# A change to a kernel

A Trainium2 kernel in raw Bass. Each change is traced through the code before it is run; then its result is given, and at the end why.

## The inputs

From the reference program:

~~~python
kernel_name = 'mk_seq_postln_d1_jaxref_r8_3568e0'
~~~

The reference program's inputs, by name, type and shape:

~~~text
L0_attn_x: float32 [2, 1024, 128]
L0_attn_Wq: float32 [128, 128]
L0_attn_bq: float32 [128]
L0_attn_Wk: float32 [128, 128]
L0_attn_bk: float32 [128]
L0_attn_Wv: float32 [128, 128]
L0_attn_bv: float32 [128]
L0_attn_Wo: float32 [128, 128]
L0_attn_bo: float32 [128]
L0_attn_Wpk: float32 [128, 128]
L0_attn_bpk: float32 [128]
L0_attn_Wpq: float32 [128, 128]
L0_attn_bpq: float32 [128]
L0_attn_rel_emb: float32 [128, 128]
L0_ffn_W1: float32 [8, 128, 256]
L0_ffn_b1: float32 [8, 256]
L0_ffn_W3: float32 [8, 128, 256]
L0_ffn_b3: float32 [8, 256]
L0_ffn_W2: float32 [8, 256, 128]
L0_ffn_b2: float32 [8, 128]
L0_ffn_Wg: float32 [128, 8]
L0_ffn_bg: float32 [8]
L0_ffn_Wf: float32 [128, 128]
L0_ffn_bf: float32 [128]
~~~

## The kernel

This version passes the check below. Parts that the changes do not touch are left out, as marked.

~~~python
import concourse.bass as bass
from concourse import mybir
from contextlib import ExitStack
F32 = mybir.dt.float32
BF16 = mybir.dt.bfloat16
ALU = mybir.AluOpType
ACT = mybir.ActivationFunctionType
AX_X = mybir.AxisListType.X
B, T, D = 2, 1024, 128
H, DK = 16, 8
P = 128
NT = T // P
UNITS = B * H
S = 128
HALF = S // 2
ROWS = 48
NEAR = 3 * P
QH = 512
SCALE = 1.0 / 24.0 ** 0.5
# ... lines 20 to 26 stand in the diff
    pool.wait_ge(sem, done + 1)
    nc.gpsimd.affine_select(out=mask[:], in_=mask[:], compare_op=ALU.is_ge, fill=0.0, base=0,
                            pattern=[[-DK, H]], channel_multiplier=1).then_inc(sem, 1)
    pool.wait_ge(sem, done + 2)
    nc.gpsimd.affine_select(out=mask[:], in_=mask[:], compare_op=ALU.is_ge, fill=0.0, base=DK - 1,
                            pattern=[[DK, H]], channel_multiplier=-1).then_inc(sem, 1)
    pool.wait_ge(sem, done + 3)
def prologue(nc, a, scr, keep):
    ctx = ExitStack()
    with ctx:
        def sb(name, shape, dt=F32):
# ... lines 38 to 44 stand in the diff
        bv_row = sb("bv_row", [P, D])
        bo_row = sb("bo_row", [P, D])
        xT = sb("xT", [P, B * T])
        wT = sb("wT", [P, 5, D])
# ... lines 49 to 55 stand in the diff
        posrest = sb("posrest", [P, 2 * S])
# ... lines 57 to 63 stand in the diff
        hmask = sb("hmask", [P, H])
        ps = [ctx.enter_context(nc.psum_tensor(f"pp{i}", [P, QH], F32)) for i in range(8)]
        x_in, w_in, b_in = sem("x_in"), sem("w_in"), sem("b_in")
# ... lines 67 to 77 stand in the diff
            xv = a["L0_attn_x"].rearrange("b (t p) d -> p (b t) d", p=P)
            for g in range(4):
                sp.dma_start(x_sb[:, 4 * g:4 * g + 4, :], xv[:, 4 * g:4 * g + 4, :]).then_inc(x_in, 16)
# ... lines 81 to 118 stand in the diff
        def _(pool):
            nc.gpsimd.memset(turn[:], 0.0).then_inc(turned, 1)
            pool.wait_ge(turned, 1)
            nc.gpsimd.affine_select(out=turn[:], in_=turn[:], compare_op=ALU.not_equal, fill=1.0,
                                    base=-S, pattern=[[1, S]], channel_multiplier=1).then_inc(turned, 1)
            pool.wait_ge(turned, 2)
            nc.gpsimd.affine_select(out=turn[:], in_=turn[:], compare_op=ALU.not_equal, fill=1.0,
                                    base=0, pattern=[[1, S]], channel_multiplier=1).then_inc(turned, 1)
            nc.gpsimd.memset(keep["ident"][:], 0.0).then_inc(masks, 1)
            pool.wait_ge(masks, 1)
# ... lines 129 to 134 stand in the diff
            nc.gpsimd.affine_select(out=keep["identb"][:], in_=keep["identb"][:], compare_op=ALU.not_equal, fill=1.0,
                                    base=0, pattern=[[-1, P]], channel_multiplier=1).then_inc(masks, 1)
            nc.gpsimd.memset(keep["cmask"][:], 1.0).then_inc(masks, 1)
            pool.wait_ge(masks, 7)
            nc.gpsimd.affine_select(out=keep["cmask"][:], in_=keep["cmask"][:], compare_op=ALU.is_ge, fill=0.0,
                                    base=-S, pattern=[[1, S]], channel_multiplier=1).then_inc(masks, 1)
            nc.gpsimd.memset(keep["pmask"][:], 1.0).then_inc(masks, 1)
            pool.wait_ge(masks, 9)
            for half, bound in ((0, HALF), (1, HALF + S)):
                m = keep["pmask"][half * HALF:(half + 1) * HALF, :]
                nc.gpsimd.affine_select(out=m, in_=m, compare_op=ALU.is_ge, fill=0.0,
# ... lines 146 to 154 stand in the diff
        def _(pe):
            pe.wait_ge(ident_ready, 1)
            step = 0
            def bank():
                if step >= 8:
                    pe.wait_ge(copied, step - 7)
                return ps[step % 8]
            for g in range(4):
# ... lines 163 to 166 left out
                last.then_inc(pe_bank, 1)
# ... lines 168 to 170 left out
            for g in range(2):
                o = bank()
                for i in range(4):
                    src = rel_sb[:] if g == 1 and i >= 2 else w_sb[:, 4 * g + i, :]
                    perm = turn[:] if g == 1 and i == 3 else keep["ident"][:]
                    last = nc.tensor.transpose(o[:, i * P:(i + 1) * P], src, perm)
                last.then_inc(pe_bank, 1)
                step += 1
            for which in range(2):
                for g in range(4):
                    o = bank()
                    if which == 0:
                        pe.wait_ge(copied, 6)
                    nc.tensor.matmul(o[:], wT[:, which, :], xT[:, g * QH:(g + 1) * QH], start=True, stop=True)\
                        .then_inc(pe_bank, 1)
                    step += 1
            o = bank()
            nc.tensor.matmul(o[:, 0:S], wT[:, 3, :], relT[:, 0, :], start=True, stop=True)
            nc.tensor.matmul(o[:, S:2 * S], wT[:, 4, :], relT[:, 1, :], start=True, stop=True).then_inc(pe_bank, 1)
            step += 1
            for g in range(4):
                o = bank()
                for i in range(4):
                    last = nc.tensor.matmul(o[:, i * P:(i + 1) * P], xT[:, (4 * g + i) * P:(4 * g + i + 1) * P],
# ... lines 195 to 201 stand in the diff
                nc.tensor.matmul(o[32:64, :], ends[:, 1, :], qk[:, 1, g * QH:(g + 1) * QH], start=True, stop=True)\
# ... lines 203 to 214 stand in the diff
                    nc.scalar.activation(xT[:, step * QH:(step + 1) * QH], o[:], ACT.Copy).then_inc(copied, 1)
                elif step == 4:
                    nc.scalar.activation(wT[:, 0:4, :].rearrange("p a b -> p (a b)"), o[:], ACT.Copy).then_inc(copied, 1)
# ... lines 218 to 224 stand in the diff
                                         bias=bias[:, which:which + 1]).then_inc(copied, 1)
                elif step == 14:
                    nc.scalar.activation(pos[:, 0, :], o[:, 0:S], ACT.Identity, bias=bias[:, 2:3])
                    nc.scalar.activation(pos[:, 1, :], o[:, S:2 * S], ACT.Identity, bias=bias[:, 3:4]).then_inc(copied, 1)
# ... lines 229 to 234 stand in the diff
            def step(ins):
# ... lines 236 to 275 stand in the diff
        def sb(name, shape, dt=F32):
            return ctx.enter_context(nc.sbuf_tensor(name, shape, dt))
# ... lines 278 to 293 stand in the diff
        pvs = [sb(f"pvs{i}", [P, QH]) for i in range(2)]
        csum = sb("csum", [P, 4, DK + 1])
        crec = sb("crec", [P, 4])
        nat = [ctx.enter_context(nc.psum_tensor(f"nat{i}", [P, T], F32)) for i in range(2)]
        tps = [ctx.enter_context(nc.psum_tensor(f"tps{i}", [P, QH], F32)) for i in range(2)]
# ... lines 299 to 306 stand in the diff
        fix_done, rel_done = sem("fix_done"), sem("rel_done")
        skew_out = [sem(f"skew_out{i}") for i in range(2)]
        skew_in = [sem(f"skew_in{i}") for i in range(2)]
        nat_done, near_done, far_done = sem("nat_done"), sem("near_done"), sem("far_done")
        m_step, m_done, mT_done, m_rows = sem("m_step"), sem("m_done"), sem("mT_done"), sem("m_rows")
# ... lines 312 to 318 stand in the diff
            lo, hi = near_cols(t)
            return [(i + 1, c0, c1) for i, (c0, c1) in enumerate(((0, lo), (hi, T))) if c1 > c0]
        FAR = [sum(len(far_pieces(t)) for t in range(n)) for n in range(NT + 1)]
        def slots():
            return range(-SLOTS_BEFORE, UNITS + SLOTS_AFTER)
# ... lines 324 to 368 stand in the diff
                        sp.wait_ge(pv_done, 4 * (u - 3))
                    sp.dma_start(vst[u % 4][:].rearrange("p t n -> p (t n)"), scr["v"][u]).then_inc(v_in[u % 4], 16)
                    i = u % 2
                    ring = i * 2 * NT * P * 2 * S
                    if u >= 2:
                        sp.wait_ge(skew_in[i], 32 * (u // 2))
                    for kind in range(2):
                        sp.wait_ge(rel_done, 2 * u + kind + 1)
                        dst = bass.AP(scr["ring"], ring + kind * NT * P * 2 * S, [[2 * S, P], [P * 2 * S, NT], [1, S]])
                        sp.dma_start(dst, raw[i][:, kind, :, :]).then_inc(skew_out[kind], 16)
# ... lines 379 to 395 stand in the diff
                    continue
                r = raw[u % 2]
                for kind in range(2):
                    pool.wait_ge(raw_copied, 4 * u + 2 * kind + 2)
                    if 2 * u + kind >= 1:
                        pool.wait_ge(rel_done, 2 * u + kind)
                    mask, col = ((keep["cmask"], S - 1), (keep["pmask"], 0))[kind]
                    for t in range(NT):
                        last = nc.gpsimd.tensor_scalar(fix[:, t, :], mask[:], r[:, kind, t, col:col + 1], 0.0,
                                                       ALU.mult, ALU.add)
                    last.then_inc(fix_done, 1)
                    pool.wait_ge(fix_done, 2 * u + kind + 1)
# ... lines 408 to 417 stand in the diff
                    pe.wait_ge(far_done, FAR[NT] * ((n - 2) // NT) + FAR[(n - 2) % NT + 1])
                o, q, k = nat[t % 2], qst[u % 4], kst[u % 4]
                pk = skew[u % 2][:, 1]
                edge = min(t * P + HALF, T)
                jobs = []
                for side, c0, c1 in ((0, 0, edge), (1, edge, T)):
                    for b0 in (0, QH):
                        l, r = max(c0, b0), min(c1, b0 + QH)
                        if r > l:
                            jobs.append((b0, l, lambda st_, l=l, r=r, side=side: nc.tensor.matmul(
# ... lines 428 to 440 left out
            def transposed(u, n):
                half, kt = n // NT, n % NT
# ... lines 443 to 448 left out
                first, last = True, None
                n0, n1 = max(h0, (kt - 1) * P), min(h1, kt * P + P + HALF)
                for side, c0, c1 in ((1, h0, min(h1, (kt - 1) * P)), (0, max(h0, kt * P + P + HALF), h1)):
                    if c1 > c0:
                        last = nc.tensor.matmul(o[:, c0 - h0:c1 - h0], k[0:T_ROWS, side, kt * P:(kt + 1) * P],
                                                q[0:T_ROWS, c0:c1], start=first, stop=False, skip_group_check=True)
                        first = False
                if n1 > n0:
                    last = nc.tensor.matmul(o[:, n0 - h0:n1 - h0], k[M_ROW:T_ROWS, 0, kt * P:(kt + 1) * P],
                                            q[M_ROW:T_ROWS, n0:n1], start=first, stop=False, skip_group_check=True)
                    first = False
                    for qt, p1, x0 in ((kt - 1, P, 2 * P), (kt, P, P), (kt + 1, HALF, 0)):
                        c = qt * P
                        if h0 <= c < h1 and 0 <= qt < NT:
                            last = nc.tensor.matmul(o[:, c - h0:c - h0 + p1], G[0:p1, qt, x0:x0 + P],
                                                    ident[0:p1, 0:p1], start=False, stop=True,
                                                    is_transpose=True, skip_group_check=True)
                last.then_inc(t_done, 1)
            for s in slots():
# ... lines 468 to 480 stand in the diff
                    u, tiles = t_tiles(s, t)
                    if tiles and tiles[0] == 0:
                        pe.wait_ge(m_rows, u + 1)
                    for n in tiles:
                        transposed(u, n)
                    if t in PV_AT:
                        lag, g = PV_AT[t]
                        u = s - lag
                        if unit(u):
                            pe.wait_ge(exp_done, 16 * u + 4 * g + 4)
                            if g == 0:
                                pe.wait_ge(v_in[u % 4], 16 * (u // 4 + 1))
                            if g % 2 == 0 and 2 * u + g // 2 >= 1:
                                pe.wait_ge(pv_copied, 2 * u + g // 2)
                            for j in range(4):
# ... lines 496 to 531 stand in the diff
        @block.scalar
        def _(act):
            for s in slots():
                for t in range(NT):
                    u, tiles = t_tiles(s, t)
                    for n in tiles:
                        g = 16 * u + n
                        act.wait_ge(t_done, g + 1)
# ... lines 540 to 546 stand in the diff
                    if t in (3, 7):
                        u, half = (s - 2, 1) if t == 3 else (s - 1, 0)
                        if unit(u):
                            act.wait_ge(pv_done, 4 * u + 2 * half + 2)
# ... lines 551 to 558 stand in the diff
                            act.wait_ge(skew_out[kind], 16 * (u - 1))
                        nc.scalar.activation(raw[u % 2][:, kind, 4 * half:4 * half + 4, :].rearrange("p t s -> p (t s)"),
# ... lines 561 to 569 stand in the diff
            def m_wait(ins):
                steps[0] += 1
                ins.then_inc(m_step, 1)
                v.wait_ge(m_step, steps[0])
            def finish(u, half):
                v.wait_ge(finT_done, 2 * u + half + 1)
                nc.vector.tensor_reduce(csum[:], misc[:].rearrange("p (t j n) -> p t n j", t=4, j=4)[:, :, 0:DK + 1, :],
                                        AX_X, ALU.add).then_inc(fin_step, 1)
                fins[0] += 1
                v.wait_ge(fin_step, fins[0])
                nc.vector.reciprocal(crec[:], csum[:, :, DK]).then_inc(fin_step, 1)
                fins[0] += 1
                v.wait_ge(fin_step, fins[0])
                b, h = u // H, u % H
                nc.vector.tensor_tensor(keep["ctx"][:, b * NT + 4 * half:b * NT + 4 * half + 4, h * DK:(h + 1) * DK],
                                        csum[:, :, 0:DK], crec[:].unsqueeze(2).to_broadcast([P, 4, DK]),
                                        ALU.mult).then_inc(fin_done, 1)
                v.wait_ge(fin_done, 2 * u + half + 1)
            for s in slots():
                for t in range(NT):
                    if unit(s):
                        u = s
                        v.wait_ge(nat_done, NT * u + t + 1)
                        if t == 0 and u >= 2:
                            v.wait_ge(t_done, 16 * (u - 1))
                        if t == 0 and u >= 1:
                            v.wait_ge(m_step, steps[0])
                        lo, hi = near_cols(t)
                        x0 = lo - (t - 1) * P
                        x1 = x0 + hi - lo
                        nc.vector.tensor_tensor_reduce(out=near[u % 2][:, t, x0:x1], in0=nat[t % 2][:, lo:hi],
                                                       in1=skew[u % 2][:, 0, t, x0:x1], scale=1.0, scalar=LOW,
                                                       op0=ALU.add, op1=ALU.max,
                                                       accum_out=st[:, t, 0:1]).then_inc(near_done, 1)
# ... lines 604 to 611 stand in the diff
                    m_wait(nc.vector.tensor_reduce(mx[:], st[:], AX_X, ALU.max))
                    if s >= 1:
                        v.wait_ge(mT_done, s)
                        v.wait_ge(m_done, s)
# ... lines 616 to 623 stand in the diff
    with ctx:
        def sb(name, shape, dt=F32):
            return ctx.enter_context(nc.sbuf_tensor(name, shape, dt))
        def sem(name):
            return ctx.enter_context(nc.semaphore(name))
        ident = keep["ident"]
        w1 = sb("w1", [P, NE, HID])
        w3 = sb("w3", [P, NE, HID])
        w2 = sb("w2", [P, NE, 2, D])
# ... lines 633 to 661 left out
        ps = [ctx.enter_context(nc.psum_tensor(f"pf{i}", [P, QH], F32)) for i in range(8)]
        wa_in, wb_in, mk = sem("wa_in"), sem("wb_in"), sem("mk")
        ctxT, ctxT_c, proj, yadd = sem("ctxT"), sem("ctxT_c"), sem("proj"), sem("yadd")
        dv, rs, rt, x1_done = sem("dv"), sem("rs"), sem("rt"), sem("x1_done")
        x1T, x1T_c, lg, lgc = sem("x1T"), sem("x1T_c"), sem("lg"), sem("lgc")
        glog, gexp, gwd, gwTd, gwTc, b2d, b2c, bd = (sem(n) for n in ("glog", "gexp", "gwd", "gwTd", "gwTc", "b2d", "b2c", "bd"))
        up, h3c, hgd, hsd, down, mixed = (sem(n) for n in ("up", "h3c", "hgd", "hsd", "down", "mixed"))
        mixT, mixT_c, fin, fy, rs2, rt2, od, stored = (sem(n) for n in ("mixT", "mixT_c", "fin", "fy", "rs2", "rt2", "od", "stored"))
# ... lines 670 to 708 left out
                    last = nc.tensor.transpose(ps[g % 2][:, i * P:(i + 1) * P], keep["ctx"][:, 4 * g + i, :], ident[:])
# ... lines 710 to 826 left out
        def _(v):
            count = [0]
            def step(ins):
                count[0] += 1
                ins.then_inc(dv, 1)
                v.wait_ge(dv, count[0])
# ... lines 833 to 868 left out
            for t0 in range(NTOK):
# ... lines 870 to 872 left out
                last = nc.vector.tensor_tensor(ties[:, t0], other, mine, ALU.is_equal)
# ... lines 874 to 885 left out
            def mix(k):
# ... lines 887 to 889 left out
                for i in range(4):
                    tt = 4 * g + i
# ... lines 892 to 894 left out
            for n, (g, e, c) in enumerate(units):
# ... lines 896 to 901 left out
                nc.vector.scalar_tensor_tensor(out=hg[n % 2][:], in0=ps[(n % 3) * 2 + 1][:], scalar=b1[:, e, c:c + 1],
                                               in1=h3b[n % 2][:], op0=ALU.add, op1=ALU.mult).then_inc(hgd, 1)
# ... lines 904 to 908 left out
            for i in range(NTOK):
                last = nc.vector.tensor_tensor(x1[:, i, :], x1[:, i, :], bf[:], ALU.add)
            step(last)
            for g in range(4):
                v.wait_ge(fin, g + 1)
                for i in range(4):
                    nc.vector.tensor_tensor(acc[:, 4 * g + i, :], ps[2 + g % 2][:, i * P:(i + 1) * P],
                                            x1[:, 4 * g + i, :], ALU.add).then_inc(fy, 1)
# ... lines 917 to 925 left out
def build(nc, a, out):
    scr = {
        "qparts": nc.dram_tensor("qparts", [UNITS, 3, DK, T], BF16, kind="Internal"),
        "kparts": nc.dram_tensor("kparts", [UNITS, 3, DK, T], BF16, kind="Internal"),
        "far": nc.dram_tensor("far_rows", [UNITS, 4, 3, T], BF16, kind="Internal"),
        "v": nc.dram_tensor("v_units", [UNITS, P, NT * 32], F32, kind="Internal"),
        "tab": nc.dram_tensor("pos_parts", [3, P, 2 * S], BF16, kind="Internal"),
        "ring": nc.dram_tensor("skew_ring", [2, 2, NT * P, 2 * S], F32, kind="Internal"),
    }
    ctx = ExitStack()
    with ctx:
        keep = {}
        for name, shape, dt in (("ident", [P, P], F32), ("identb", [P, P], BF16), ("cmask", [P, S], F32),
# ... lines 939 to 944 stand in the diff
def kernel(**inputs):
    import numpy as np
    import concourse.bacc as bacc
# ... lines 948 to 950 left out
    for name in NAMES:
        x = np.ascontiguousarray(inputs[name])
        arrays[f"in_{name}"] = x
        args[name] = nc.dram_tensor(f"in_{name}", x.shape, mybir.dt.from_np(x.dtype), kind="ExternalInput").ap()
# ... lines 955 to 957 left out
~~~

## The check

Each version is built for the chip and then run in the instruction-level simulator with its race detector on. The run must end, and the outputs must be finite and agree with the reference within bounds. A version can fail by a data race, a semaphore race, a deadlock, NaN or inf, wrong values, a read of memory that it has not written, or a refusal by the build. The simulator fills memory that was never written with NaN and refuses most reads of bytes that still belong to an earlier tile.

## Change 1, to the kernel above

~~~diff
--- before.py
+++ after.py
@@ -20,7 +20,8 @@
 LOW = -3.0e38
 NE, HID = 8, 256
 EPS = 1e-5
-A_L, ONE_L, A_R, ONE_R, BASE_ROWS, M_ROW, T_ROWS = 48, 51, 54, 57, 60, 64, 66
+B_L, A_L, B_R, A_R, BASE_ROWS, M_ROW, T_ROWS = 48, 51, 54, 57, 60, 64, 66
+Q_ORDER, K_ORDER = (0, 0, 0, 1, 1, 2), (0, 1, 2, 0, 1, 0)
 SLOTS_BEFORE, SLOTS_AFTER = 2, 2
 def head_mask(nc, pool, mask, sem, done):
     nc.gpsimd.memset(mask[:], 1.0).then_inc(sem, 1)
@@ -38,7 +39,7 @@
             return ctx.enter_context(nc.sbuf_tensor(name, shape, dt))
         def sem(name):
             return ctx.enter_context(nc.semaphore(name))
-        x_sb = sb("x_sb", [P, B * NT, D])
+        x_sb = keep["xb"]
         w_sb = sb("w_sb", [P, 6, D])
         rel_sb = sb("rel_sb", [P, D])
         bias = sb("bias", [P, 4])
@@ -49,7 +50,7 @@
         relT = sb("relT", [P, 2, S])
         turn = sb("turn", [P, S])
         qk = sb("qk", [P, 2, B * T])
-        rest = sb("rest", [P, B * T])
+        rest = sb("rest", [P, 2, T])
         parts = [sb(f"parts_{n}", [P, 3, B * T], BF16) for n in "qk"]
         pos = sb("pos", [P, 2, S])
         posrel = sb("posrel", [P, 2 * S])
@@ -57,7 +58,6 @@
         posparts = sb("posparts", [P, 3, 2 * S], BF16)
         ends = sb("ends", [P, 2, 2 * H])
         far = sb("far", [4 * H, B * T])
-        farrest = sb("farrest", [4 * H, B * T])
         farparts = sb("farparts", [4 * H, 3, B * T], BF16)
         vall = sb("vall", [P, UNITS, NT, 32])
         zeros = sb("zeros", [P, S])
@@ -67,11 +67,15 @@
         masks, turned = sem("masks"), sem("turned")
         ident_ready, vfill, zero_ready = sem("ident_ready"), sem("vfill"), sem("zero_ready")
         pe_bank, copied = sem("pe_bank"), sem("copied")
-        split, pos_split, far_split = sem("split"), sem("pos_split"), sem("far_split")
+        first_part, split, pos_split = sem("first_part"), sem("split"), sem("pos_split")
+        ends_set = sem("ends_set")
+        tab_out, rows_set = sem("tab_out"), sem("rows_set")
         dve = sem("dve")
         v_done, xb_done = sem("v_done"), sem("xb_done")
         stored = sem("stored")
         block = ctx.enter_context(nc.Block())
+        CHUNKS = [(0, 0), (1, 0), (2, 0), (0, 1), (1, 1), (2, 1)]
+        zrow = sb("zrow", [6, T], BF16)
         STEPS = 4 + 2 + 4 + 4 + 1 + 4 + 4
         @block.sync
         def _(sp):
@@ -81,38 +85,42 @@
             for i, n in enumerate(["Wq", "Wk", "Wv", "Wpk", "Wpq", "Wo"]):
                 sp.dma_start(w_sb[:, i, :], a["L0_attn_" + n]).then_inc(w_in, 16)
             sp.dma_start(rel_sb[:], a["L0_attn_rel_emb"]).then_inc(w_in, 16)
-            for i, n in enumerate(["bq", "bk", "bpk", "bpq"]):
-                sp.dma_start(bias[:, i:i + 1], a["L0_attn_" + n].unsqueeze(1)).then_inc(b_in, 16)
-            sp.dma_start(bv_row[:], a["L0_attn_bv"].partition_broadcast(P)).then_inc(b_in, 16)
-            sp.dma_start(bo_row[:], a["L0_attn_bo"].partition_broadcast(P)).then_inc(b_in, 16)
             n = 0
             sp.wait_ge(zero_ready, 1)
-            for r in range(2):
-                for kind in range(2):
-                    for t in range(NT):
-                        base = ((r * 2 + kind) * NT + t) * P * 2 * S
-                        sp.dma_start(bass.AP(scr["ring"], base + S, [[2 * S, P], [1, S]]), zeros[:]).then_inc(stored, 16)
-                        n += 1
+            sp.dma_start(bass.AP(scr["ring"], S, [[2 * S, P], [P * 2 * S, 4 * NT], [1, S]]),
+                         zeros[:].unsqueeze(1).to_broadcast([P, 4 * NT, S])).then_inc(stored, 16)
+            sp.wait_ge(rows_set, 9)
+            for i in range(4):
+                sp.dma_start(keep["kst"][i][B_R:B_R + 6, 0, :], zrow[:]).then_inc(stored, 16)
+                sp.dma_start(keep["kst"][i][B_L:B_L + 6, 1, :], zrow[:]).then_inc(stored, 16)
+                sp.dma_start(keep["qst"][i][BASE_ROWS:M_ROW, :], zrow[0:4, :]).then_inc(stored, 16)
+            n += 13
             sp.wait_ge(pos_split, 1)
             for part in range(3):
-                sp.dma_start(scr["tab"][part], posparts[:, part, :]).then_inc(stored, 16)
-                n += 1
-            for which, name in enumerate(["qparts", "kparts"]):
-                sp.wait_ge(split, which + 1)
-                for b in range(B):
+                sp.dma_start(scr["tab"][part], posparts[:, part, :]).then_inc(tab_out, 16)
+            sp.wait_ge(tab_out, 48)
+            for which, order in ((0, K_ORDER), (1, Q_ORDER)):
+                for r, part in enumerate(order):
+                    src = bass.AP(scr["tab"], part * P * 2 * S + which * S, [[2 * S, DK], [DK * 2 * S, H], [1, S]])
+                    sp.dma_start(keep["tab"][8 * r:8 * r + 8, which, :, :], src).then_inc(stored, 16)
+                    n += 1
+            for c, (which, b) in enumerate(CHUNKS):
+                sp.wait_ge(split, c + 1)
+                if which < 2:
                     for part in range(3):
-                        dst = bass.AP(scr[name], (b * H * 3 + part) * DK * T, [[3 * DK * T, H], [T, DK], [1, T]])
+                        dst = bass.AP(scr[("qparts", "kparts")[which]], (b * H * 3 + part) * DK * T,
+                                      [[3 * DK * T, H], [T, DK], [1, T]])
                         sp.dma_start(dst, parts[which][:, part, b * T:(b + 1) * T]).then_inc(stored, 16)
-                        n += 1
-            sp.wait_ge(v_done, 16)
-            sp.wait_ge(vfill, 2)
-            sp.dma_start(scr["v"][:].rearrange("u p n -> p u n"), vall[:].rearrange("p u t n -> p u (t n)")).then_inc(stored, 16)
-            n += 1
-            sp.wait_ge(far_split, 1)
-            for b in range(B):
-                for part in range(3):
-                    dst = bass.AP(scr["far"], b * H * 12 * T + part * T, [[3 * T, 4], [12 * T, H], [1, T]])
-                    sp.dma_start(dst, farparts[:, part, b * T:(b + 1) * T]).then_inc(stored, 16)
+                else:
+                    for part in range(3):
+                        dst = bass.AP(scr["far"], b * H * 12 * T + part * T, [[3 * T, 4], [12 * T, H], [1, T]])
+                        sp.dma_start(dst, farparts[:, part, b * T:(b + 1) * T]).then_inc(stored, 16)
+                n += 3
+                if c == 2:
+                    sp.wait_ge(v_done, 16)
+                    sp.wait_ge(vfill, 2)
+                    sp.dma_start(scr["v"][:].rearrange("u p n -> p u n"), vall[:].rearrange("p u t n -> p u (t n)"))\
+                        .then_inc(stored, 16)
                     n += 1
             sp.wait_ge(stored, 16 * n)
         @block.gpsimd
@@ -129,6 +137,10 @@
             nc.gpsimd.affine_select(out=keep["ident"][:], in_=keep["ident"][:], compare_op=ALU.not_equal, fill=1.0,
                                     base=0, pattern=[[-1, P]], channel_multiplier=1).then_inc(ident_ready, 1)
             nc.gpsimd.memset(zeros[:], 0.0).then_inc(zero_ready, 1)
+            for i, n in enumerate(["bq", "bk", "bpk", "bpq"]):
+                pool.dma_start(bias[:, i:i + 1], a["L0_attn_" + n].unsqueeze(1)).then_inc(b_in, 16)
+            pool.dma_start(bv_row[:], a["L0_attn_bv"].partition_broadcast(P)).then_inc(b_in, 16)
+            pool.dma_start(bo_row[:], a["L0_attn_bo"].partition_broadcast(P)).then_inc(b_in, 16)
             head_mask(nc, pool, hmask, masks, 1)
             nc.gpsimd.memset(keep["identb"][:], 0.0).then_inc(masks, 1)
             pool.wait_ge(masks, 5)
@@ -146,9 +158,14 @@
                                         base=bound - 1 - half * HALF, pattern=[[-1, S]],
                                         channel_multiplier=-1).then_inc(masks, 1)
                 pool.wait_ge(masks, 10 + half)
+            nc.gpsimd.memset(zrow[:], 0.0).then_inc(rows_set, 1)
+            for i in range(4):
+                nc.gpsimd.memset(keep["kst"][i][:], 1.0).then_inc(rows_set, 1)
+                nc.gpsimd.memset(keep["qst"][i][:], 1.0).then_inc(rows_set, 1)
             pool.wait_ge(masks, 11)
             pool.wait_ge(b_in, 96)
             pool.wait_ge(x_in, 64)
+            pool.wait_ge(copied, 4)
             nc.gpsimd.tensor_tensor(keep["xb"][:], x_sb[:], bo_row[:].unsqueeze(1).to_broadcast([P, B * NT, D]),
                                     ALU.add).then_inc(xb_done, 1)
         @block.tensor
@@ -195,7 +212,7 @@
                                             wT[:, 2, :], start=True, stop=True)
                 last.then_inc(pe_bank, 1)
                 step += 1
-            pe.wait_ge(pos_split, 2)
+            pe.wait_ge(ends_set, 1)
             for g in range(4):
                 o = bank()
                 nc.tensor.matmul(o[0:32, :], ends[:, 0, :], qk[:, 0, g * QH:(g + 1) * QH], start=True, stop=True)
@@ -203,12 +220,14 @@
                     .then_inc(pe_bank, 1)
                 step += 1
             assert step == STEPS
+        def chunk_src(which, b):
+            return far[:, b * T:(b + 1) * T] if which == 2 else qk[:, which, b * T:(b + 1) * T]
+        def chunk_part(which, b, part):
+            return (farparts if which == 2 else parts[which])[:, part, b * T:(b + 1) * T]
         @block.scalar
         def _(act):
-            act.wait_ge(b_in, 96)
-            for step in range(STEPS):
-                if 15 <= step <= 18:
-                    continue
+            copies = [0]
+            def evacuate(step):
                 act.wait_ge(pe_bank, step + 1)
                 o = ps[step % 8]
                 if step < 4:
@@ -218,7 +237,8 @@
                 elif step == 5:
                     nc.scalar.activation(wT[:, 4, :], o[:, 0:P], ACT.Copy)
                     nc.scalar.activation(keep["woT"][:], o[:, P:2 * P], ACT.Copy)
-                    nc.scalar.activation(relT[:].rearrange("p a s -> p (a s)"), o[:, 2 * P:4 * P], ACT.Copy).then_inc(copied, 1)
+                    nc.scalar.activation(relT[:].rearrange("p a s -> p (a s)"), o[:, 2 * P:4 * P], ACT.Copy)\
+                        .then_inc(copied, 1)
                 elif step < 14:
                     which, g = (step - 6) // 4, (step - 6) % 4
                     nc.scalar.activation(qk[:, which, g * QH:(g + 1) * QH], o[:], ACT.Identity,
@@ -229,6 +249,19 @@
                 else:
                     g = step - 19
                     nc.scalar.activation(far[:, g * QH:(g + 1) * QH], o[0:4 * H, :], ACT.Copy).then_inc(copied, 1)
+                copies[0] += 1
+            def first(which, b):
+                act.wait_ge(copied, copies[0])
+                nc.scalar.activation(chunk_part(which, b, 0), chunk_src(which, b), ACT.Copy).then_inc(first_part, 1)
+            act.wait_ge(b_in, 96)
+            for step in range(15):
+                evacuate(step)
+            first(0, 0)
+            first(1, 0)
+            for step in range(19, STEPS):
+                evacuate(step)
+            for which, b in CHUNKS[2:]:
+                first(which, b)
         @block.vector
         def _(v):
             count = [0]
@@ -236,40 +269,40 @@
                 count[0] += 1
                 ins.then_inc(dve, 1)
                 v.wait_ge(dve, count[0])
-            def split3(src, rem, out, done):
-                step(nc.vector.tensor_copy(out[0], src))
+            def rest_parts(src, rem, out, done):
                 step(nc.vector.tensor_tensor(rem, src, out[0], ALU.subtract))
                 step(nc.vector.tensor_copy(out[1], rem))
                 nc.vector.tensor_tensor(out[2], rem, out[1], ALU.subtract).then_inc(done, 1)
             step(nc.vector.memset(vall[:, :, :, DK:], 0.0))
             nc.vector.memset(vall[:, :, :, DK:DK + 1], 1.0).then_inc(vfill, 2)
             v.wait_ge(copied, 15)
-            v.wait_ge(masks, 11)
-            step(nc.vector.tensor_scalar(posrel[:, 0:S], pos[:, 0, :], pos[:, 0, 0:1], None, ALU.subtract))
+            v.wait_ge(masks, 4)
+            nc.vector.tensor_scalar(posrel[:, 0:S], pos[:, 0, :], pos[:, 0, 0:1], None, ALU.subtract)
             nc.vector.tensor_scalar(posrel[:, S:S + 1], pos[:, 1, 1:2], pos[:, 1, 0:1], None, ALU.subtract)
             step(nc.vector.tensor_scalar(posrel[:, S + 1:2 * S], pos[:, 1, 1:S], pos[:, 1, 0:1], None, ALU.subtract))
-            split3(posrel[:], posrest[:], [posparts[:, i, :] for i in range(3)], pos_split)
             for which, col, at in ((0, 0, 0), (0, S - 1, H), (1, 0, 0), (1, 1, H)):
                 last = nc.vector.tensor_scalar(ends[:, which, at:at + H], hmask[:], pos[:, which, col:col + 1],
                                                None, ALU.mult)
-            last.then_inc(pos_split, 1)
-            v.wait_ge(vfill, 2)
-            for g in range(4):
-                v.wait_ge(pe_bank, 16 + g)
-                for i in range(4):
-                    t16 = 4 * g + i
-                    b, t = t16 // NT, t16 % NT
-                    ins = nc.vector.tensor_tensor(vall[:, b * H:(b + 1) * H, t, 0:DK],
-                                                  ps[(15 + g) % 8][:, i * P:(i + 1) * P].rearrange("p (h d) -> p h d", d=DK),
-                                                  bv_row[:].rearrange("p (h d) -> p h d", d=DK), ALU.add)
-                    ins.then_inc(v_done, 1)
-            for which in range(2):
-                if which == 1:
-                    v.wait_ge(split, 1)
-                split3(qk[:, which, :], rest[:], [parts[which][:, i, :] for i in range(3)], split)
-            v.wait_ge(copied, STEPS - 4)
-            v.wait_ge(split, 2)
-            split3(far[:], farrest[:], [farparts[:, i, :] for i in range(3)], far_split)
+            last.then_inc(ends_set, 1)
+            step(nc.vector.tensor_copy(posparts[:, 0, :], posrel[:]))
+            rest_parts(posrel[:], posrest[:], [posparts[:, i, :] for i in range(3)], pos_split)
+            for c, (which, b) in enumerate(CHUNKS):
+                v.wait_ge(first_part, c + 1)
+                if c >= 2:
+                    v.wait_ge(split, c - 1)
+                src, rem = chunk_src(which, b), rest[:, c % 2, :]
+                if which == 2:
+                    rem = rest[0:4 * H, c % 2, :]
+                rest_parts(src, rem, [chunk_part(which, b, i) for i in range(3)], split)
+                if c == 1:
+                    v.wait_ge(vfill, 2)
+                    for t16 in range(B * NT):
+                        g, i = t16 // 4, t16 % 4
+                        v.wait_ge(pe_bank, 16 + g)
+                        bb, t = t16 // NT, t16 % NT
+                        nc.vector.tensor_tensor(vall[:, bb * H:(bb + 1) * H, t, 0:DK],
+                                                ps[(15 + g) % 8][:, i * P:(i + 1) * P].rearrange("p (h d) -> p h d", d=DK),
+                                                bv_row[:].rearrange("p (h d) -> p h d", d=DK), ALU.add).then_inc(v_done, 1)
 def attention(nc, a, scr, keep):
     ctx = ExitStack()
     with ctx:
@@ -278,16 +311,15 @@
         def sem(name):
             return ctx.enter_context(nc.semaphore(name))
         ident, identb = keep["ident"], keep["identb"]
-        tab = sb("tab", [ROWS, 2, H, S], BF16)
-        qst = [sb(f"qst{i}", [T_ROWS, T], BF16) for i in range(4)]
-        kst = [sb(f"kst{i}", [T_ROWS, 2, T], BF16) for i in range(4)]
+        tab, qst, kst = keep["tab"], keep["qst"], keep["kst"]
+        rawq = [sb(f"rawq{i}", [ROWS, T], BF16) for i in range(2)]
+        rawk = [sb(f"rawk{i}", [ROWS, T], BF16) for i in range(2)]
         vst = [sb(f"vst{i}", [P, NT, 32]) for i in range(4)]
         raw = [sb(f"raw{i}", [P, 2, NT, S]) for i in range(2)]
         fix = sb("fix", [P, NT, S])
         skew = [sb(f"skew{i}", [P, 2, NT, NEAR]) for i in range(2)]
         near = [sb(f"near{i}", [P, NT, NEAR]) for i in range(2)]
         probs = sb("probs", [P, 16, QH])
-        zrow = sb("zrow", [6, T], BF16)
         st = sb("st", [P, NT, 3])
         mx = sb("mx", [P, NT])
         mparts = sb("mparts", [P, NT, 2], BF16)
@@ -299,8 +331,8 @@
         pv = ctx.enter_context(nc.psum_tensor("pv", [P, QH], F32))
         misc = ctx.enter_context(nc.psum_tensor("misc", [P, QH], F32))
         misc_b = misc[:].bitcast(BF16)
-        filled, zeroed = sem("filled"), sem("zeroed")
-        tab_in = sem("tab_in")
+        zeroed = sem("zeroed")
+        raw_in = [sem(f"raw_in{i}") for i in range(2)]
         unit_in = [sem(f"unit_in{i}") for i in range(4)]
         v_in = [sem(f"v_in{i}") for i in range(4)]
         raw_done, raw_copied = sem("raw_done"), sem("raw_copied")
@@ -312,7 +344,8 @@
         t_done, exp_done = sem("t_done"), sem("exp_done")
         pv_done, pv_copied = sem("pv_done"), sem("pv_copied")
         finT_done, fin_step, fin_done = sem("finT_done"), sem("fin_step"), sem("fin_done")
-        LOADS = 3 + 2 + 6 + 2
+        LOADS = 3 + 3 + 2 + 2
+        RAW_LOADS = 6
         def near_cols(t):
             return max(0, (t - 1) * P), min(T, (t + 2) * P)
         def far_pieces(t):
@@ -324,45 +357,44 @@
         def unit(u):
             return 0 <= u < UNITS
         def t_tiles(s, t):
-            u, i = (s - 1, t - 2) if t >= 2 else (s - 2, t + 6)
+            u, i = (s - 1, t - 3) if t >= 3 else (s - 2, t + 5)
             return (u, (2 * i, 2 * i + 1)) if unit(u) else (u, ())
-        PV_AT = {1: (2, 2), 3: (2, 3), 5: (1, 0), 7: (1, 1)}
+        PV_AT = {5: (1, 0), 7: (1, 1), 1: (2, 2), 3: (2, 3)}
+        FIN_AT = {0: 0, 4: 1}
         block = ctx.enter_context(nc.Block())
         @block.sync
         def _(sp):
-            order_q, order_k = (0, 0, 0, 1, 1, 2), (0, 1, 2, 0, 1, 0)
-            n = 0
-            for which, order in ((0, order_k), (1, order_q)):
-                for r, part in enumerate(order):
-                    src = bass.AP(scr["tab"], part * P * 2 * S + which * S,
-                                  [[2 * S, DK], [DK * 2 * S, H], [1, S]])
-                    sp.dma_start(tab[8 * r:8 * r + 8, which, :, :], src).then_inc(tab_in, 16)
-                    n += 1
-            sp.wait_ge(filled, 12)
-            for i in range(4):
-                sp.dma_start(kst[i][A_R:A_R + 6, 0, :], zrow[:]).then_inc(tab_in, 16)
-                sp.dma_start(kst[i][A_L:A_L + 6, 1, :], zrow[:]).then_inc(tab_in, 16)
-                sp.dma_start(qst[i][BASE_ROWS:M_ROW, :], zrow[0:4, :]).then_inc(tab_in, 16)
+            def load_parts(name, u, order, dsts, done):
+                if order is Q_ORDER:
+                    for r0, reps, part in ((0, 3, 0), (24, 2, 1), (40, 1, 2)):
+                        for dst in dsts:
+                            sp.dma_start(dst[r0:r0 + 8 * reps], bass.AP(scr[name], (u * 3 + part) * DK * T,
+                                                                       [[0, reps], [T, DK], [1, T]])).then_inc(done, 16)
+                else:
+                    for r0, parts in ((0, 3), (24, 2), (40, 1)):
+                        src = [[T, parts * DK], [1, T]]
+                        if len(dsts[0].shape) == 3:
+                            src = [[T, parts * DK], [0, 2], [1, T]]
+                        sp.dma_start(dsts[0][r0:r0 + 8 * parts], bass.AP(scr[name], u * 3 * DK * T, src)).then_inc(done, 16)
             for s in slots():
                 u = s + 2
+                if unit(u):
+                    i = u % 2
+                    if u >= 2:
+                        sp.wait_ge(raw_done, 4 * (u - 1))
+                    load_parts("qparts", u, Q_ORDER, [rawq[i]], raw_in[i])
+                    load_parts("kparts", u, K_ORDER, [rawk[i]], raw_in[i])
+                u = s + 1
                 if unit(u):
                     i = u % 4
                     if u >= 4:
                         sp.wait_ge(t_done, 16 * (u - 3))
                     done = unit_in[i]
-                    for r0, reps, part in ((0, 3, 0), (24, 2, 1), (40, 1, 2)):
-                        src = bass.AP(scr["qparts"], (u * 3 + part) * DK * T, [[0, reps], [T, DK], [1, T]])
-                        sp.dma_start(qst[i][r0:r0 + 8 * reps, :], src).then_inc(done, 16)
-                    for r0, kind in ((A_L, 0), (A_R, 1)):
-                        sp.dma_start(qst[i][r0:r0 + 3, :],
-                                     bass.AP(scr["far"], (u * 4 + kind) * 3 * T, [[T, 3], [1, T]])).then_inc(done, 16)
-                    for side in range(2):
-                        for r0, np_ in ((0, 3), (24, 2), (40, 1)):
-                            src = bass.AP(scr["kparts"], u * 3 * DK * T, [[T, np_ * DK], [1, T]])
-                            sp.dma_start(kst[i][r0:r0 + 8 * np_, side, :], src).then_inc(done, 16)
-                        r0 = (ONE_L, ONE_R)[side]
-                        sp.dma_start(kst[i][r0:r0 + 3, side, :],
-                                     bass.AP(scr["far"], (u * 4 + 2 + side) * 3 * T, [[T, 3], [1, T]])).then_inc(done, 16)
+                    load_parts("qparts", u, Q_ORDER, [qst[i]], done)
+                    load_parts("kparts", u, K_ORDER, [kst[i]], done)
+                    for kind, dst in enumerate((qst[i][A_L:A_L + 3], qst[i][A_R:A_R + 3], kst[i][B_L:B_L + 3, 0],
+                                                kst[i][B_R:B_R + 3, 1])):
+                        sp.dma_start(dst, bass.AP(scr["far"], (u * 4 + kind) * 3 * T, [[T, 3], [1, T]])).then_inc(done, 16)
                 u = s + 1
                 if unit(u):
                     if u >= 4:
@@ -379,17 +411,16 @@
                     if u >= 2:
                         sp.wait_ge(near_done, NT * (u - 1))
                         sp.wait_ge(nat_done, NT * (u - 1))
-                    else:
-                        sp.wait_ge(zeroed, 2)
                     for kind in range(2):
                         sp.wait_ge(skew_out[kind], 16 * (u + 1))
                         src = bass.AP(scr["ring"], ring + kind * NT * P * 2 * S, [[2 * S - 1, P], [P * 2 * S, NT], [1, 2 * S]])
                         sp.dma_start(skew[i][:, kind, :, HALF:HALF + 2 * S], src).then_inc(skew_in[i], 16)
         @block.gpsimd
         def _(pool):
-            nc.gpsimd.memset(zrow[:], 0.0).then_inc(filled, 4)
             for i in range(2):
-                nc.gpsimd.memset(skew[i][:], 0.0).then_inc(zeroed, 1)
+                for c in (0, NEAR - HALF):
+                    nc.gpsimd.memset(skew[i][:, :, :, c:c + HALF].rearrange("p a t c -> p (a t) c"), 0.0)\
+                        .then_inc(zeroed, 1)
             for s in slots():
                 u = s + 2
                 if not unit(u):
@@ -408,10 +439,11 @@
                     nc.gpsimd.tensor_tensor(r[:, kind], r[:, kind], fix[:], ALU.subtract).then_inc(rel_done, 1)
         @block.tensor
         def _(pe):
-            pe.wait_ge(tab_in, 16 * (12 + 12))
+            pe.wait_ge(zeroed, 4)
             def natural(u, t):
                 n = NT * u + t
                 if t == 0:
+                    pe.wait_ge(unit_in[u % 4], 16 * LOADS * (u // 4 + 1))
                     pe.wait_ge(skew_in[u % 2], 32 * (u // 2 + 1))
                 if n >= 2:
                     pe.wait_ge(near_done, n - 1)
@@ -468,13 +500,13 @@
                 for t in range(NT):
                     if unit(s):
                         natural(s, t)
-                    if t == 1 and unit(s - 1):
+                    if t == 2 and unit(s - 1):
                         u = s - 1
                         pe.wait_ge(m_done, u + 1)
-                        if unit(u - 2):
-                            pe.wait_ge(fin_done, 2 * (u - 1))
-                        if unit(u + 2):
-                            pe.wait_ge(raw_copied, 4 * (u + 3))
+                        if unit(s - 2):
+                            pe.wait_ge(fin_done, 2 * (s - 2) + 1)
+                        elif unit(s + 1):
+                            pe.wait_ge(raw_copied, 4 * (s + 2))
                         for i in range(NT):
                             last = nc.tensor.transpose(misc_b[0:2, i * P:(i + 1) * P], mparts[:, i, :], identb[:])
                         last.then_inc(mT_done, 1)
@@ -496,36 +528,35 @@
                                 last = nc.tensor.matmul(pv[32 * j:32 * j + 32, :], vst[u % 4][:, 4 * (g % 2) + j, :],
                                                         probs[:, 4 * g + j, :], start=g % 2 == 0, stop=g % 2 == 1)
                             last.then_inc(pv_done, 1)
-                    if t in (2, 7) and unit(s - 2):
-                        u, half = s - 2, int(t == 7)
+                    if t in FIN_AT and unit(s - 2):
+                        u, half = s - 2, FIN_AT[t]
                         pe.wait_ge(pv_copied, 2 * u + half + 1)
-                        if half == 0 and unit(s - 1):
-                            pe.wait_ge(m_rows, s)
                         if half == 0:
+                            if unit(s + 1):
+                                pe.wait_ge(raw_copied, 4 * (s + 2))
                             if u >= 1:
                                 pe.wait_ge(fin_done, 2 * u)
                         else:
                             pe.wait_ge(fin_done, 2 * u + 1)
-                            if unit(s + 2):
-                                pe.wait_ge(raw_copied, 4 * (s + 3))
+                            if unit(s - 1):
+                                pe.wait_ge(m_rows, s)
                         for i in range(4):
                             last = nc.tensor.transpose(misc[:, i * P:(i + 1) * P], pvs[half][:, i * P:(i + 1) * P], ident[:])
                         last.then_inc(finT_done, 1)
-                    if 3 <= t <= 6 and unit(s + 2):
-                        u, r = s + 2, t - 3
+                    if 4 <= t <= 7 and unit(s + 2):
+                        u, r = s + 2, t - 4
                         kind, half = r // 2, r % 2
                         if r == 0:
-                            pe.wait_ge(unit_in[u % 4], 16 * LOADS * (u // 4 + 1))
-                            if unit(s - 1):
+                            pe.wait_ge(raw_in[u % 2], 16 * RAW_LOADS * (u // 2 + 1))
+                            if unit(s - 2):
+                                pe.wait_ge(fin_done, 2 * (s - 1))
+                            elif unit(s - 1):
                                 pe.wait_ge(m_rows, s)
-                            if unit(s - 2):
-                                pe.wait_ge(fin_done, 2 * (s - 2) + 1)
                         if 4 * u + r >= 1:
                             pe.wait_ge(raw_copied, 4 * u + r)
                         for i in range(4):
                             tt = 4 * half + i
-                            lhs = (qst[u % 4][0:ROWS, tt * P:(tt + 1) * P] if kind == 0
-                                   else kst[u % 4][0:ROWS, 0, tt * P:(tt + 1) * P])
+                            lhs = (rawq, rawk)[kind][u % 2][:, tt * P:(tt + 1) * P]
                             last = nc.tensor.matmul(misc[:, i * P:(i + 1) * P], lhs, tab[:, kind, u % H, :],
                                                     start=True, stop=True)
                         last.then_inc(raw_done, 1)
@@ -540,7 +571,7 @@
                         if u >= 1:
                             act.wait_ge(pv_done, 4 * (u - 1) + n // 4 + 1)
                         nc.scalar.activation(probs[:, n, :], tps[n % 2][:], ACT.Exp, scale=SCALE).then_inc(exp_done, 1)
-                    if t == 1 and unit(s - 1):
+                    if t == 2 and unit(s - 1):
                         u = s - 1
                         act.wait_ge(mT_done, u + 1)
                         nc.scalar.activation(qst[u % 4][M_ROW:T_ROWS, :], misc_b[0:2, :], ACT.Copy).then_inc(m_rows, 1)
@@ -551,8 +582,8 @@
                             if u >= 1:
                                 act.wait_ge(finT_done, 2 * (u - 1) + half + 1)
                             nc.scalar.activation(pvs[half][:], pv[:], ACT.Copy).then_inc(pv_copied, 1)
-                    if 3 <= t <= 6 and unit(s + 2):
-                        u, r = s + 2, t - 3
+                    if 4 <= t <= 7 and unit(s + 2):
+                        u, r = s + 2, t - 4
                         kind, half = r // 2, r % 2
                         act.wait_ge(raw_done, 4 * u + r + 1)
                         if u >= 2:
@@ -561,9 +592,7 @@
                                              misc[:], ACT.Copy).then_inc(raw_copied, 1)
         @block.vector
         def _(v):
-            for i in range(4):
-                nc.vector.memset(kst[i][:], 1.0).then_inc(filled, 1)
-                nc.vector.memset(qst[i][:], 1.0).then_inc(filled, 1)
+            v.wait_ge(zeroed, 4)
             nc.vector.memset(st[:], LOW).then_inc(m_step, 1)
             v.wait_ge(m_step, 1)
             steps, fins = [1], [0]
@@ -604,8 +633,8 @@
                         for piece, c0, c1 in far_pieces(t):
                             nc.vector.reduce_max(st[:, t, piece:piece + 1], nat[t % 2][:, c0:c1], AX_X)\
                                 .then_inc(far_done, 1)
-                    if t == 2 and unit(s - 2):
-                        finish(s - 2, 0)
+                    if t in FIN_AT and unit(s - 2):
+                        finish(s - 2, FIN_AT[t])
                 if unit(s):
                     v.wait_ge(near_done, NT * (s + 1))
                     v.wait_ge(far_done, FAR[NT] * (s + 1))
@@ -616,8 +645,6 @@
                     m_wait(nc.vector.tensor_scalar(mparts[:, :, 0], mx[:], -1.0, None, ALU.mult))
                     nc.vector.scalar_tensor_tensor(out=mparts[:, :, 1], in0=mx[:], scalar=-1.0, in1=mparts[:, :, 0],
                                                    op0=ALU.mult, op1=ALU.subtract).then_inc(m_done, 1)
-                if unit(s - 2):
-                    finish(s - 2, 1)
 def ffn(nc, a, keep, out):
     ctx = ExitStack()
     NTOK = B * NT
@@ -939,6 +966,9 @@
                                 ("pmask", [P, S], F32), ("woT", [P, P], F32), ("xb", [P, B * NT, D], F32),
                                 ("ctx", [P, B * NT, D], F32)):
             keep[name] = ctx.enter_context(nc.sbuf_tensor(name, shape, dt))
+        keep["tab"] = ctx.enter_context(nc.sbuf_tensor("tab", [ROWS, 2, H, S], BF16))
+        keep["qst"] = [ctx.enter_context(nc.sbuf_tensor(f"qst{i}", [T_ROWS, T], BF16)) for i in range(4)]
+        keep["kst"] = [ctx.enter_context(nc.sbuf_tensor(f"kst{i}", [T_ROWS, 2, T], BF16)) for i in range(4)]
         prologue(nc, a, scr, keep)
         attention(nc, a, scr, keep)
         ffn(nc, a, keep, out)
~~~

### Trace

1. Hunks in order.
 - Constants: far rows renamed and moved (B_L 48, A_L 51, B_R 54, A_R 57).
 - Prologue buffers: `x_sb` becomes `keep["xb"]`, `rest` is halved, `farrest` goes, `zrow` and new semaphores arrive.
 - Prologue SP: one ring-zero DMA, row zeroing, table load through `tab_out`, stores by CHUNKS.
 - Prologue Pool: bias DMAs and kst/qst memsets.
 - PE: waits `ends_set`. ACT: `evacuate`/`first`. DVE: `rest_parts` per chunk.
 - Attention buffers: tab, qst, kst come from keep; `rawq`/`rawk` and `raw_in` are new; LOADS and RAW_LOADS.
 - Scheduling: `t_tiles`, `PV_AT`, `FIN_AT`, SP loads, skew edge memsets, PE `natural` waits, the m transpose at t 2, finishes at t 0 and 4, raw at t 4..7, with ACT and DVE to match.
 - build: tab, qst, kst allocated in keep.

2. Do the new rows still pair? q gets far kind 0 at 51:54 and kind 1 at 57:60; k gets kind 2 at 48:51 side 0 and kind 3 at 54:57 side 1. Zero rows are k 54:60 on side 0, k 48:54 on side 1, and q 60:64. The other rows are ones from the Pool memsets, which SP awaits with `sp.wait_ge(rows_set, 9)` (1 + 8). Each far row meets a ones row, so the pairing holds.

3. Is `x_sb` overwritten while still being transposed? Pool writes `keep["xb"]` after `pool.wait_ge(copied, 4)`. ACT's first four copies follow the four x-transpose banks by `pe_bank`, so the reads are over.

4. Prologue chunk counts. `first(0,0)` and `first(1,0)` follow `copied` 15, and the last four first parts follow `copied` 19. DVE reuses `rest[:, c % 2]` for c=2 after `split` 1, and for c=5 after `split` 4. PE step 22 needs `copied` 15, which the first fifteen evacuations give. The v banks for steps 15..18 are 7, 0, 1, 2, while steps 19..22 use 3..6, so DVE's later reads collide with none of them. SP's `n` is 13 + 12 + 18 + 1, matching its DMAs on `stored`; the table stores use `tab_out` 48.

5. Space. Persistent buffers grow by tab 8 KiB, qst 8 KiB and kst 16 KiB, to about 50 KiB. The prologue then holds about 175 KiB and attention about 190 KiB from the printed buffers, below the roughly 208 KiB the Trainium skill gives as usable. The ffn total cannot be formed, since its lines are left out.

6. Load counts. LOADS = 10: three q, three k (both sides by a step-0 source dimension), four far. RAW_LOADS = 6: three and three. `raw_in[i]` reuse for u waits `raw_done` 4(u-1), the end of unit u-2. qst/kst reuse waits `t_done` 16(u-3), the end of unit u-4. `natural` now waits `unit_in`. The skew memsets cover columns 0:64 and 320:384, and the DMA fills 64:320; both PE and DVE wait `zeroed` 4.

7. Start of attention. Slot -2: SP loads raw parts of unit 0, and PE computes raw at t 4..7. Slot -1: SP loads unit 0, stores its ring and reads skew. Slot 0: naturals of unit 0. Slot 1: t=2 does the m transpose of unit 0, needing `m_done` 1 and `raw_copied` 12; unit 2's raw ran in slot 0, so this is available. Nothing stops here.

8. The moved tiles. `u, i = (s - 1, t - 3) if t >= 3 else (s - 2, t + 5)`. For unit 0: slot 1, t=3..7 gives i=0..4, tiles 0..9. Slot 2, t=0 gives 10, 11; t=1 gives 12, 13; t=2 gives 14, 15. Each call ends with `last.then_inc(t_done, 1)`, so `t_done` reaches 16 only after the calls at slot 2, t=2. With the old formula the last pair fell at t=1.

9. Question: does anything needed before slot 2, t=2 on PE wait for `t_done` 16? DVE in slot 2, t=0 has `if t == 0 and u >= 2: v.wait_ge(t_done, 16 * (u - 1))`, that is 16, because it overwrites `near[0]`, last used by unit 0. The diff leaves this line alone. It stands before the `tensor_tensor_reduce` that increments `near_done`.

10. PE in slot 2. The loop body calls `natural(s, t)` first and the transposed tiles later in the same t.
 - t=0: n=16, `pe.wait_ge(near_done, n - 1)` asks 15. Units 0 and 1 give 16 increments in all, so it passes; tiles 10, 11 follow. The finish at t=0 needs `pv_copied` 1, made by ACT at slot 1, t=7, and `raw_copied` 16, made in slot 1.
 - t=1: n=17 asks `near_done` 16, met; tiles 12, 13 bring `t_done` to 14.
 - t=2: n=18 asks `near_done` 17.
 The 17th increment is DVE's unit 2, t=0 reduction, which is held at `t_done` 16. Tiles 14 and 15 come after `natural(2, 2)` on the same PE stream.

11. Can another path break this cycle? Only the printed `tensor_tensor_reduce` increments `near_done`, once per (u, t), and only `transposed` increments `t_done`. PE waits sit in its own instruction stream, so tiles 14 and 15 cannot pass the wait. ACT and Pool increment neither semaphore. DVE is stuck before its `finish` at t=0 too. The cycle is PE (`near_done` 17) → DVE (`t_done` 16) → PE, whatever the timing.

12. Was it closed before? In the old code tiles 14, 15 were at t=1, ahead of `natural(2, 2)`; hence `t_done` 16 was reachable and DVE advanced. The one-step shift of `t_tiles` removes that slack.

13. Remaining places, briefly. `misc` in slot 2: t=0 finish, t=2 m transpose waiting `fin_done` 1, t=4 finish waiting `m_rows` 2, raw waiting `fin_done` 2. This chain is consistent but is never reached beyond t=2.

14. Weighing: rows, counts and prologue ordering close on printed lines, while the cycle at slot 2, t=2 holds on every schedule and comes before any output. The forecast is a hang in attention, PE waiting for `near_done` 17 and DVE for `t_done` 16.

Verdict before the run: it deadlocks (chance of passing: 3 in 100).

### Result

The version deadlocked.

~~~text
DeadlockException: Deadlock detected!
simulate(): machine quiescent with 8 timeline(s) still parked — deadlock:
  Core 0: PE waits for DVE, DVE waits for PE.
  Core 0: PE is stuck at I-2501 (EventSemaphore, just before kernel.py:459): near_done (Sem140) is 16 and must be >= 17. DVE I-14320 (ISA, kernel.py:629) would add 1, but comes 2 instructions after I-10805, where DVE is stuck; 239 more instructions would add to it.
  Core 0: DVE is stuck at I-10805 (EventSemaphore, just before kernel.py:629): t_done (Sem146) is 14 and must be >= 16. PE I-2524 (Matmult, kernel.py:495) would add 1, but comes 21 instructions after I-2501, where PE is stuck; 497 more instructions would add to it.
  Core 0: ACT is stuck at I-8648 (Activation, kernel.py:573): t_done (Sem146) is 14 and must be >= 15. PE I-2524 (Matmult, kernel.py:495) would add 1, but comes 21 instructions after I-2501, where PE is stuck; 497 more instructions would add to it.
  Core 0: PL is stuck at I-1515 (EventSemaphore, just before kernel.py:435): raw_copied (Sem132) is 16 and must be >= 18. ACT I-8669 (Activation, kernel.py:591) would add 1, but comes 13 instructions after I-8648, where ACT is stuck; 111 more instructions would add to it.
  Core 0: SP is stuck at I-560 (DMACopy, kernel.py:371): t_done (Sem146) is 14 and must be >= 16. PE I-2524 (Matmult, kernel.py:495) would add 1, but comes 21 instructions after I-2501, where PE is stuck; 497 more instructions would add to it.
~~~

## Trying a fix

Steps 9 to 11 found it: DVE at line 629 wants `t_done` 16 and has 14; PE before line 459 wants `near_done` 17 and has 16. The repair needs per-half waits: half 0 (tiles 0 to 7) reads `qt` 0 to 3, half 1 reads `qt` 4 to 7.

~~~diff
--- before.py
+++ after.py
@@ -620,6 +620,6 @@
                         u = s
                         v.wait_ge(nat_done, NT * u + t + 1)
-                        if t == 0 and u >= 2:
-                            v.wait_ge(t_done, 16 * (u - 1))
+                        if t in (0, NT // 2) and u >= 2:
+                            v.wait_ge(t_done, 16 * (u - 2) + (NT if t == 0 else 2 * NT))
                         if t == 0 and u >= 1:
                             v.wait_ge(m_step, steps[0])
~~~

DVE at t=0 of slot 2 now asks `t_done` 8, reached in slot 1, so `near_done` 17 arrives before `natural(2, 2)`. At t=4 it asks 16, reached at t=2. The main risk is a data race if the left-out lines set `h0` or `G` otherwise than the half split `QH` suggests. The later `misc` and `pv` waits close when recounted; faults from where the run stopped in slot 2 onward stay untested, and no space is added. Chance of passing: 88 in 100.

The patched version passed the check.

The run confirms that the hang is gone with no race reported, though the patched version was not run on a chip. The patch cures the fault and keeps the shifted tiles; it adds a wait at t=4. The split of `qt` by halves rests on the left-out lines that set `h0`, `h1` and `G`. The forecast says that the repair needs per-half waits, but they are only one way: running tiles 14 and 15 ahead of both `natural(2, 2)` and the m transpose would also open the cycle.

## Why change 1 failed

Each engine runs its own stream in program order, so a wait must not ask for a count whose increments stand, on another engine, behind a wait for this engine's own later work, directly or through further engines. The new `t_tiles` expression broke this rule by moving a unit's last two tiles to t=2. Before the change they ran at t=1, ahead of `natural(2, 2)`, and that order protected DVE's unedited wait.

A chip would likely hang too (not run): the waits are in the program, and the Trainium skill's page on debugging hangs names unsatisfiable semaphore waits as a cause.

The trace in hindsight. Steps 8 to 10 decided it, and they hold. One detail of step 1 is false: `rest` is not halved, since `[P, B * T]` and `[P, 2, T]` hold the same 2048 elements per partition; the verdict does not rest on it.

Step 3 rests partly on left-out PE transpose lines. Step 5 leaves the ffn total open; the build did run here. The chain in step 13 was not reached from the m transpose at t=2 onward in the failing run, since PE stopped at `natural(2, 2)` before it; the patched version ran through it and passed.

To carry over. When a change delays a stage, recheck every wait on that stage's counter, the unedited ones included, in each engine's own instruction order, from the first slot where the buffer is reused.
